# Top-k selection, split-precision attention, RK4 coupled scan and GRU scan

A Trainium2 kernel in raw Bass, and a series of changes to it. Each change is traced through the code, then its result is given.

The kernel first searches a per-batch threshold bit by bit: Vector writes comparison masks, the PE counts them against ones, Scalar copies the counts into `c16`, and the PE totals let Vector decide the next bit. Meanwhile 16 weight pieces are loaded into `STG`, split into a high and a low fp16 part in `HALF`, and stored by the sync queue to the DRAM scratch `W16`. Attention then runs per batch on projection weights reloaded from that scratch, and the results land in `R_T`, the buffer that held the pieces. Finally groups of 8 time steps run an RK4 scan with coupling and, two groups behind, a GRU scan. Every engine has its own stream, and explicit semaphore waits order the streams and the reuse of the shared buffers.

## The inputs

The reference program's inputs, by name, type and shape:

~~~text
x: float32 [4, 512, 512]
fside_BxSx1_0: float32 [4, 512, 1]
cond_2048: float32 [4, 512]
L1_cond_W_emb: float32 [512, 1024]
L1_cond_b_emb: float32 [1024]
L1_cond_g_norm: float32 [512]
L1_cond_W_qkv: float32 [512, 1536]
L1_cond_g_q: float32 [32]
L1_cond_g_k: float32 [32]
L1_cond_W_out: float32 [512, 512]
L2_cond_coupling: float32 [512, 512]
L2_cond_bias: float32 [512]
L3_cond_W_ih: float32 [512, 1536]
L3_cond_W_hh: float32 [512, 1536]
L3_cond_b_ih: float32 [1536]
L3_cond_b_hh: float32 [1536]
~~~

## The kernel

This version passes the check below. Parts that the changes do not touch are left out, as marked.

~~~python
from contextlib import ExitStack
import concourse.bass as bass
from concourse import mybir
F32 = mybir.dt.float32
F16 = mybir.dt.float16
BF16 = mybir.dt.bfloat16
I32 = mybir.dt.int32
ALU = mybir.AluOpType
ACT = mybir.ActivationFunctionType
AX_X = mybir.AxisListType.X
P = 128
NB, T, D = 4, 512, 512
KC = D // P
TC = T // P
NT = NB * TC
S16 = KC * NB
HEADS, DH = 16, 32
TOPK = 5120
DIAGONAL = -3.0e38
C_QKV, C_OUT, C_IH, C_HH, C_CPL, C_ALL = 0, 1536, 2048, 3584, 5120, 5632
W_PIECE = C_ALL // 4
DT, EPSILON, ALPHA, BETA, CLAMP = 0.01, 0.08, 0.7, 0.8, 20.0
C_STAGE = [0.5 * DT, 0.5 * DT, DT, DT / 6.0]
W_SCALE = 128.0
GB = 8
NG = T // GB
LAG = 2
GH_CUT = [0, 0, 32, 64, 96]
GI_CUT = [0, 0] + [min(96, 14 * k) for k in range(1, GB)]
CPL_EARLY = 16
PRE = 19
PRE_AT = [0, 5, 9, 13]
def mixed_scan_kernel(nc, x, side, condT, cond, W_emb, b_emb, g_norm, g_qk, W_all, bias_l2, b_gates, out):
    ctx = ExitStack()
    with ctx:
        def sb(name, shape, dt=F32):
            return ctx.enter_context(nc.sbuf_tensor(name, shape, dt))
        def sem(name):
            return ctx.enter_context(nc.semaphore(name))
        bank = [ctx.enter_context(nc.psum_tensor(f"bank{i}", [P, 512], F32)) for i in range(8)]
        R_X = sb("R_X", [P, 8192])
        R_A = sb("R_A", [P, 12288])
        R_B = sb("R_B", [P, 4096])
        R_T = sb("R_T", [P, (T + 1) * S16])
        R_H = sb("R_H", [P, 6144])
        W_Q = sb("W_Q", [P, 2, KC, 1536], F16)
        W_O = sb("W_O", [P, 2, KC, 512], F16)
        X = R_X[:, :].rearrange("p (b t d) -> p b t d", b=NB, t=TC)
        ADJ = R_A[:, 0:8192].rearrange("p (b t d) -> p b t d", b=NB, t=TC)
        ADJ_B = R_A[:, 0:8192].rearrange("p (b n) -> p b n", b=NB)
        TRUNC = R_A[:, 8192:12288].bitcast(BF16).rearrange("p (b n) -> p b n", b=NB)
        MASK = R_B[:, 0:2048].bitcast(F16).rearrange("p (u n) -> p u n", u=2)
        TB = R_B[:, 2048:4096].rearrange("p (b d) -> p b d", b=NB)
        STG = R_T[:, 0:2 * W_PIECE].rearrange("p (u n) -> p u n", u=2)
        HALF = R_T[:, 2 * W_PIECE:4 * W_PIECE].bitcast(F16).rearrange("p (u h n) -> p u h n", u=2, h=2)
        W_SCALES = R_T[:, 4 * W_PIECE:5 * W_PIECE]
        WE = R_H[:, 0:4096].rearrange("p (k n) -> p k n", k=KC)
        X1T = R_T[:, 0:T * 16].rearrange("p (t c b) -> p t c b", t=T, c=KC)
        X1F = R_T[:, 0:(T + 1) * 16].rearrange("p (t s) -> p t s", t=T + 1)
        W_HH = R_X[:, 0:6144].bitcast(F16).rearrange("p (h k n) -> p h k n", h=2, k=KC)
        W_CP = R_X[:, 6144:8192].bitcast(F16).rearrange("p (h k n) -> p h k n", h=2, k=KC)
        W_IH = R_A[:, 0:6144].bitcast(F16).rearrange("p (h k n) -> p h k n", h=2, k=KC)
        W16 = nc.dram_tensor("w16_scratch", (P, 2, KC, C_ALL), F16, kind="Internal").ap()
        QKD = nc.dram_tensor("qk_scratch", (8, 2, P, T), F16, kind="Internal").ap()
        W16F = W16.rearrange("p h k n -> p h (k n)")
        XN = R_H[:, 0:2048].bitcast(F16).rearrange("p (h k n) -> p h k n", h=2, k=KC)
        OTH = XN
        OT = R_H[:, 2048:4096].rearrange("p (c n) -> p c n", c=KC)
        XB = OT
        QKH = R_H[:, 4096:5120].bitcast(F16).rearrange("p (u h n) -> p u h n", u=2, h=2)
        xnf = R_H[:, 5120:6144].rearrange("p (u n) -> p u n", u=2)
        XH = R_B[:, 0:2048].rearrange("p (t d) -> p t d", t=TC)
        PT = R_B[:, :].rearrange("p (u k n) -> p u k n", u=2, k=KC)
        QS = R_A[:, 0:4096].bitcast(F16).rearrange("p (h n) -> p h n", h=HEADS)
        KS = R_A[:, 4096:8192].bitcast(F16).rearrange("p (h n) -> p h n", h=HEADS)
        V = R_A[:, 8192:12288].rearrange("p (t h e) -> p t h e", t=TC, h=HEADS)
        X1V = R_T[:, 0:T * S16].rearrange("p (t c b) -> p c b t", t=T, c=KC)
        sqf = sb("sqf", [P, 2, 512])
        sd = sb("sd", [P, 2, 512])
# ... lines 80 to 109 left out
        s_par = sem("small_loaded")
        s_we = sem("w_emb_loaded")
        s_tb = sem("cond_loaded")
        s_const = sem("constants_ready")
# ... lines 114 to 121 left out
        s_mused = sem("mask_counted")
        s_c16 = sem("counts_copied")
        s_tot = sem("totals_ready")
        s_add = sem("bit_decided")
        s_key = sem("key_ready")
        s_cand = sem("candidate_ready")
        s_bits = sem("bit_table")
        s_wld = [sem(f"piece_loaded_{u}") for u in range(2)]
        s_whi = sem("piece_hi")
        s_wsc = sem("piece_scaled")
        s_wlo = sem("piece_lo")
        s_wst = [sem(f"piece_stored_{u}") for u in range(2)]
        s_wq = sem("projection_weights")
        s_emb = sem("scale_shift_done")
        s_mod = sem("modulation")
        s_modt = sem("modulation_steps")
        s_x0 = sem("x0_ready")
        s_kv = sem("key_value_constants")
        s_xb = sem("x_rows_copied")
# ... lines 141 to 175 left out
        s_ye = sem("out_projection_read")
        s_x1 = sem("x1_ready")
        cT = sb("cT", [P, S16])
        bl2 = sb("bl2", [P, S16])
        bg24 = sb("bg24", [P, 24])
        BIASB = sb("BIASB", [P, 12, GB * NB])
        ones = sb("ones", [P, GB * NB])
        TT = sb("TT", [P, KC, 2, NB], F16)
        HH = sb("HH", [P, KC, 2, NB], F16)
# ... lines 185 to 219 left out
        Z = sb("Z", [P, 128])
        QP = bank[0][:, 0:S16]
# ... lines 222 to 224 left out
        CPL = bank[1][:, 0:32].rearrange("p (h j b) -> p h j b", h=2, j=KC)
        GHN = bank[2][:, 0:64].rearrange("p (h n b) -> p h n b", h=2, n=8)
        GHZ = bank[5][:, 0:32].rearrange("p (h n b) -> p h n b", h=2, n=4)
        GI = [bank[i][:, 0:256].rearrange("p (n h c) -> p n h c", n=4, h=2) for i in (3, 4, 6)]
        def v4(a):
            return a.rearrange("p (c b) -> p c b", b=NB)
# ... lines 231 to 271 left out
        GH_MM = [(half, k, wblk + j, slot + j)
                 for slot, wblk in ((0, 8), (4, 0), (8, 4)) for half in (1, 0) for j in range(4) for k in range(KC)]
        GI_MM = [(half, k, wblk + j) for wblk in (0, 4, 8) for j in range(4) for half in (1, 0) for k in range(KC)]
        def groups(eng, body):
            for g in range(4):
                body(g, True, g >= 1, g >= LAG, g > LAG)
            with eng.Fori(0, (NG - 4) // 2) as i:
                body(i * 2 + 4, True, True, True, True)
                body(i * 2 + 5, True, True, True, True)
            body(NG, False, True, True, True)
            body(NG + 1, False, False, True, True)
        SPLIT_MM = [(hw, hx, c) for hw, hx in ((0, 0), (0, 1), (1, 0)) for c in range(KC)]
        ST_BANK = [2, 3, 4]
        PROJ_BANK = [0, 1, 5, 2]
        PIECES = 4 * KC
        block = ctx.enter_context(nc.Block())
        @block.tensor
        def _(pe):
            def scan_group(g, rk, gi, gru, tail):
                for k in range(GB):
                    n = g * GB + k
                    m = n - LAG * GB
                    for s in range(4):
                        if rk:
                            pe.wait_ge(s_t1, n * 4 + (s + 1))
                            if not (isinstance(n, int) and n == 0 and s == 0):
                                pe.wait_ge(s_qs, n * 4 + s)
                            low = [(j, c) for j in range(KC) for c in range(KC)]
# ... lines 300 to 345 left out
            pe.wait_ge(s_par, 16 * 7)
            pe.wait_ge(s_we, 16)
            for n in range(8):
                for c in range(KC):
# ... lines 350 to 352 left out
            def count(e, pair, after_unread=False):
                for j in range(2):
                    pe.wait_ge(s_mask, e * 2 + (j + 1))
                    if j == 0 and after_unread:
                        pe.wait_ge(s_c16, e)
                    for t in range(16):
                        mm = pe.matmul(bank[pair][:, j:j + 1], MASK[:, j, t * P:(t + 1) * P], ones16[:, 0:1],
                                       start=(t == 0), stop=(t == 15))
                    mm.then_inc(s_mused, 1)
                pe.wait_ge(s_mused, e * 2 + 2)
                pe.wait_ge(s_c16, e + 1)
                pe.matmul(bank[2 + pair][:, 0:2], ones16[:, 0:P], c16[:, 2 * pair:2 * pair + 2],
                          start=True, stop=True).then_inc(s_tot, 1)
            pe.wait_ge(s_const, 1)
            count(0, 0)
            count(1, 1)
            count(2, 0)
            count(3, 1)
            count(4, 0)
            with pe.Fori(0, 14) as i:
                count(i * 2 + 5, 1)
                count(i * 2 + 6, 0)
            count(33, 0, True)
            with pe.Fori(0, 16) as i:
                count(i * 2 + 34, 1)
                count(i * 2 + 35, 0)
            pe.wait_ge(s_wq, 32)
            pe.wait_ge(s_kv, 2)
            with pe.Fori(0, NB) as b:
                for src, first, ready, read, done in ((XH, 3, s_xhat, s_xnf, s_xT), (XB, 6, s_xb, s_rawE, s_raw)):
                    pe.wait_ge(ready, b * 4 + 4)
# ... lines 384 to 390 left out
                def square_sum(cc):
                    pe.wait_ge(s_sqf, b * 8 + (cc + 1))
                    if cc < 2:
                        pe.wait_ge(s_rawE, b * 4 + 4)
                    else:
                        pe.wait_ge(s_sd, b * 8 + (cc - 1))
                    pe.matmul(bank[6 + cc % 2][:, :], blk32[:, :], sqf[:, cc % 2, :],
                              start=True, stop=True).then_inc(s_ssq, 1)
                def project_v(t):
                    if t < 2:
                        pe.wait_ge(s_xnf, b * 4 + 4)
                    else:
                        pe.wait_ge(s_ve, b * 4 + (t - 1))
                    for i, (hw, hx, c) in enumerate(SPLIT_MM):
                        mm = pe.matmul(bank[3 + t % 2][:, :], XN[:, hx, c, t * P:(t + 1) * P], W_Q[:, hw, c, 1024:1536],
                                       start=(i == 0), stop=(i == 11))
                    mm.then_inc(s_v, 1)
# ... lines 408 to 423 left out
                def logits_rows(h, t):
                    if h % 4 == 0 and t == 0:
                        pe.wait_ge(s_qks[h // 2], b * 48 + 48)
                        pe.wait_ge(s_qks[h // 2 + 1], b * 48 + 48)
                    if h == 0 and t < 2:
                        pe.wait_ge(s_qn, b * 8 + (5 + t))
                    else:
                        pe.wait_ge(s_mx, b * 64 + (4 * h + t - 1))
                    pe.matmul(bank[t % 2][:, :], QS[0:96, h, t * P:(t + 1) * P], KS[0:96, h, :],
                              start=True, stop=True).then_inc(s_a, 1)
                def max_to_row(h):
                    pe.wait_ge(s_mx, b * 64 + (4 * h + 4))
                    if h == 0:
                        pe.wait_ge(s_qn, b * 8 + 7)
                    else:
                        pe.wait_ge(s_mc, b * 16 + h)
                    for t in range(TC):
                        mm = pe.transpose(bank[5][96:128, :].bitcast(F16)[:, t * P:(t + 1) * P], M16[:, h % 2, t, :],
                                          ident16[:, :])
                    mm.then_inc(s_mt, 1)
                def logits_columns(h, t):
                    n = 4 * h + t
                    if t == 0:
                        pe.wait_ge(s_mc, b * 16 + (h + 1))
                    if n == 0:
                        pe.wait_ge(s_qn, b * 8 + 8)
                    elif n < 3:
                        pe.wait_ge(s_ve, b * 4 + 4)
                    else:
                        pe.wait_ge(s_e, b * 64 + (n - 2))
                    pe.matmul(bank[ST_BANK[n % 3]][:, :], KS[:, h, t * P:(t + 1) * P], QS[:, h, :],
                              start=True, stop=True).then_inc(s_st, 1)
                def sum_values(h, t):
                    if t == 0:
                        if h < 2:
                            pe.wait_ge(s_sd, b * 8 + 8)
                            pe.wait_ge(s_ve, b * 4 + 4)
                        else:
                            pe.wait_ge(s_oe, b * 16 + (h - 1))
                    pe.wait_ge(s_e, b * 64 + (4 * h + t + 1))
                    mm = pe.matmul(bank[6 + h % 2][0:64, :], V[:, t, h, :], PT[:, h % 2, t, :],
                                   start=(t == 0), stop=(t == 3))
                    if t == 3:
                        mm.then_inc(s_av, 1)
# ... lines 468 to 499 left out
        def _(act):
            def truncate(i):
                b, t = i // TC, i % TC
                act.wait_ge(s_diag, i + 1)
                act.activation(TRUNC[:, b, t * D:(t + 1) * D],
                               ADJ[:, b, t, :].bitcast(BF16).rearrange("p (n e) -> p e n", e=2)[:, 1, :],
                               ACT.Copy).then_inc(s_trunc, 1)
# ... lines 507 to 543 left out
            for i in range(NT - 6, NT):
                truncate(i)
            def copy_counts(e, pair):
                act.wait_ge(s_mused, e * 2 + 2)
                act.activation(c16[:, 2 * pair:2 * pair + 2], bank[pair][:, 0:2], ACT.Copy).then_inc(s_c16, 1)
            def weight_hi(i, u, first=False):
                act.wait_ge(s_wld[u], i * 16 + 16)
                if not first:
                    act.wait_ge(s_wst[u], i * 16)
                act.activation(HALF[:, u, 0, :], STG[:, u, :], ACT.Copy, scale=W_SCALE).then_inc(s_whi, 1)
            for e in range(2):
                copy_counts(e, e % 2)
            for u in range(2):
                weight_hi(0, u, True)
            for e in range(2, 5):
                copy_counts(e, e % 2)
            with act.Fori(0, 14) as i:
                copy_counts(i * 2 + 5, 1)
                copy_counts(i * 2 + 6, 0)
            copy_counts(33, 0)
            with act.Fori(0, 7) as i:
                for u in range(2):
                    copy_counts(i * 4 + (34 + 2 * u), 1)
                    copy_counts(i * 4 + (35 + 2 * u), 0)
                    weight_hi(i + 1, u)
            for e in range(62, 66):
                copy_counts(e, (e + 1) % 2)
            for i in range(NT):
                act.wait_ge(s_x0, i + 1)
                if i >= 8:
                    act.wait_ge(s_ss, i - 7)
                act.activation(PT[:, i // 4 % 2, i % 4, :], X[:, i // TC, i % TC, :], ACT.Square,
                               accum_out=ssx[:, i:i + 1]).then_inc(s_ss, 1)
            act.wait_ge(s_ss, NT)
            act.wait_ge(s_ye, 4)
            act.activation(stdx[:, :], ssx[:, :], ACT.Sqrt, bias=eps[:, 0:1], scale=1.0 / D).then_inc(s_std, 1)
            act.wait_ge(s_rstd, 1)
            with act.Fori(0, NB) as b:
                for t in range(TC):
                    act.activation(XH[:, t, :], X[:, b, t, :], ACT.Copy,
# ... lines 584 to 590 left out
                for cc in range(10):
                    if cc < 8:
# ... lines 593 to 595 left out
                        act.activation(sqf[:, cc % 2, :], bank[PROJ_BANK[cc % 4]][:, :], ACT.Square,
                                       scale=1.0 / W_SCALE).then_inc(s_sqf, 1)
                    if 1 <= cc <= 8:
                        act.wait_ge(s_ssq, b * 8 + cc)
# ... lines 600 to 608 left out
                    if 4 <= cc < 8:
                        t = cc - 4
                        act.wait_ge(s_v, b * 4 + (t + 1))
                        act.activation(V[:, t, :, 0:DH], bank[3 + t % 2][:, :].rearrange("p (h d) -> p h d", h=HEADS),
                                       ACT.Copy, scale=1.0 / W_SCALE).then_inc(s_ve, 1)
                def attention_hi(c):
                    act.wait_ge(s_ao, b * 4 + (c + 1))
                    act.activation(OTH[:, 0, c, :], OT[:, c, :], ACT.Copy).then_inc(s_oh, 1)
                def read_values(h):
                    g32 = slice(32 * (h % 4), 32 * (h % 4) + 32)
                    act.wait_ge(s_av, b * 16 + (h + 1))
                    if h in (8, 12):
                        act.wait_ge(s_ao, b * 4 + (h // 4 - 1))
                    act.activation(OT[g32, h // 4, :], bank[6 + h % 2][0:32, :], ACT.Copy)
                    act.activation(sd[g32, h // 4 % 2, :], bank[6 + h % 2][32:64, :], ACT.Copy).then_inc(s_oe, 1)
# ... lines 624 to 646 left out
        def _(v):
            def evacuate_gi(g, gate, first):
                src = GI[gate]
                v.wait_ge(s_gim, g * 3 - 2 + gate)
                if gate == 0 and not first:
                    v.wait_ge(s_gic, g - 1)
                v.scalar_tensor_tensor(out=gie[:, :, :], in0=src[:, :, 1, :], scalar=1.0 / W_SCALE,
                                       in1=BIASB[:, 4 * gate:4 * gate + 4, :], op0=ALU.mult, op1=ALU.add).then_inc(s_gie, 1)
                v.wait_ge(s_gie, g * 3 - 2 + gate)
                v.scalar_tensor_tensor(out=GIn[:, 4 * gate:4 * gate + 4, :], in0=src[:, :, 0, :], scalar=1.0 / W_SCALE,
                                       in1=gie[:, :, :], op0=ALU.mult, op1=ALU.add).then_inc(s_gin, 1)
            def tanh_low(count):
                v.wait_ge(s_tf, count)
                v.tensor_tensor(TT[:, :, 1, :], v4(tf[:, :]), TT[:, :, 0, :], ALU.subtract).then_inc(s_t2, 1)
            def gru_n(m, t):
                v.wait_ge(s_rn, m + 1)
                v.tensor_tensor(v4(npre[:, :]), v4(rn[:, :]), GIc[:, 12:16, t * NB:(t + 1) * NB],
                                ALU.add).then_inc(s_np, 1)
# ... lines 665 to 679 left out
            def cubic(count, c, q_s):
                v.wait_ge(s_sq, count)
                return v.scalar_tensor_tensor(out=ncub[:, :], in0=sq[:, :], scalar=c, in1=q_s,
                                              op0=ALU.subtract, op1=ALU.mult)
            def gru_z_half(m, t):
                v.wait_ge(s_ghz, m + 1)
                v.scalar_tensor_tensor(out=v4(zg1[:, :]), in0=GHZ[:, 1], scalar=1.0 / W_SCALE,
                                       in1=GIc[:, 8:12, t * NB:(t + 1) * NB], op0=ALU.mult, op1=ALU.add).then_inc(s_zg1, 1)
            def gru_z(m):
                v.wait_ge(s_zg1, m + 1)
                v.scalar_tensor_tensor(out=v4(zg[:, :]), in0=GHZ[:, 0], scalar=1.0 / W_SCALE,
                                       in1=v4(zg1[:, :]), op0=ALU.mult, op1=ALU.add).then_inc(s_zg, 1)
            def scan_group(g, rk, gi, gru, tail):
                for k in range(GB):
# ... lines 694 to 698 left out
                    def done(ins):
                        ins.then_inc(s_pre, 1)
                        pre[0] = pre[0] + 1
                        return pre[0]
                    for s in range(4):
# ... lines 704 to 760 left out
                        def next_p():
                            v.scalar_tensor_tensor(out=pp[(s + 1) % 4], in0=q_s, scalar=c * EPSILON, in1=gp[:, :],
                                                   op0=ALU.mult, op1=ALU.add)
# ... lines 764 to 779 left out
                        if gi and (k, s) in ((4, 1), (6, 1), (7, 2)):
                            evacuate_gi(g, {4: 0, 6: 1, 7: 2}[k], not gru)
                        if rk:
                            v.wait_ge(s_cp, n * 4 + (s + 1))
                            v.wait_ge(s_pre, b_done)
                            u_done = done(v.scalar_tensor_tensor(out=v4(part[:, :]), in0=CPL[:, 1], scalar=c / W_SCALE,
                                                                 in1=v4(base[:, :]), op0=ALU.mult, op1=ALU.add))
                            v.wait_ge(s_pre, u_done)
                            v.scalar_tensor_tensor(out=v4(QP), in0=CPL[:, 0], scalar=c / W_SCALE,
                                                   in1=v4(part[:, :]), op0=ALU.mult, op1=ALU.add).then_inc(s_q, 1)
                            v.scalar_tensor_tensor(out=v4(qq[(s + 1) % 4]), in0=CPL[:, 0], scalar=c / W_SCALE,
                                                   in1=v4(part[:, :]), op0=ALU.mult, op1=ALU.add).then_inc(s_qs, 1)
                        if gru and s == 3:
# ... lines 793 to 803 left out
            for c in range(KC):
                v.tensor_scalar(mod_b[:, c, :], bank[4][:, (4 + c) * NB:(5 + c) * NB], bemb[:, 4 + c:5 + c], None, ALU.add)
                v.tensor_scalar(mod_a[:, c, :], bank[4][:, c * NB:(c + 1) * NB], bemb[:, c:c + 1], 1.0,
                                ALU.add, ALU.add).then_inc(s_modt, 1)
            v.wait_ge(s_modt, KC)
            for c in range(KC):
                v.tensor_scalar(mod_a[:, c, :], mod_a[:, c, :], gn[:, c:c + 1], None, ALU.mult)
            v.tensor_scalar(gqs[:, :], gqk[:, :], 1.0 / W_SCALE, None, ALU.mult)
            v.wait_ge(s_bits, 1)
            v.tensor_copy(biti[:, :], bitf[:, :])
            v.memset(zero[:, :], 0)
            v.memset(cand[:, :], 0).then_inc(s_cand, 1)
            def compare(e, pair):
                for j in range(2):
                    v.wait_ge(s_cand, 1)
                    if e:
                        v.wait_ge(s_mused, e * 2 + (j - 1))
                    b = 2 * pair + j
                    v.tensor_scalar(MASK[:, j, :], ADJ_B[:, b, :], candf[:, b:b + 1], None, ALU.is_ge).then_inc(s_mask, 1)
            v.wait_ge(s_diag, NT)
            compare(0, 0)
# ... lines 825 to 833 left out
            def decide_bit(e, pair, d, bit):
                two = slice(2 * pair, 2 * pair + 2)
                if not (isinstance(d, int) and d < 4):
                    v.wait_ge(s_key, d - 3)
                v.wait_ge(s_tot, e + 1)
                v.tensor_scalar(addb[:, two], bank[2 + pair][:, 0:2], TOPK - 0.5, bitf[:, bass.ds(bit, 1)], ALU.is_ge,
                                ALU.mult).then_inc(s_add, 1)
                v.wait_ge(s_add, d + 1)
                v.scalar_tensor_tensor(out=cand[:, two], in0=addb[:, two], scalar=biti[:, bass.ds(bit + 1, 1)],
                                       in1=key[:, two], op0=ALU.bitwise_xor, op1=ALU.bitwise_xor).then_inc(s_cand, 1)
            def compare_next(e, pair, d, source, new_bit=True):
                two = slice(2 * pair, 2 * pair + 2)
                for j in range(2):
                    v.wait_ge(s_cand, d + 1)
                    v.wait_ge(s_mused, e * 2 + (j - 1))
                    v.tensor_scalar(MASK[:, j, :], source[:, 2 * pair + j, :], candf[:, 2 * pair + j:2 * pair + j + 1],
                                    None, ALU.is_ge).then_inc(s_mask, 1)
                    if j == 0 and new_bit:
                        v.tensor_tensor(key[:, two], key[:, two], addb[:, two], ALU.bitwise_xor).then_inc(s_key, 1)
            v.wait_ge(s_trunc, NT)
            compare_next(2, 0, 2, TRUNC, False)
            compare_next(3, 1, 2, TRUNC, False)
            decide_bit(2, 0, 2, 0)
            compare_next(4, 0, 3, TRUNC)
            decide_bit(3, 1, 3, 0)
            with v.Fori(0, 7) as i:
                for r in range(2):
                    compare_next(i * 4 + (5 + 2 * r), 1, i * 4 + (4 + 2 * r), TRUNC)
                    decide_bit(i * 4 + (4 + 2 * r), 0, i * 4 + (4 + 2 * r), i * 2 + (1 + r))
                    compare_next(i * 4 + (6 + 2 * r), 0, i * 4 + (5 + 2 * r), TRUNC)
                    decide_bit(i * 4 + (5 + 2 * r), 1, i * 4 + (5 + 2 * r), i * 2 + (1 + r))
            compare_next(33, 0, 32, ADJ_B, False)
            with v.Fori(0, 16) as i:
                compare_next(i * 2 + 34, 1, i * 2 + 32, ADJ_B)
                decide_bit(i * 2 + 33, 0, i * 2 + 32, i + 15)
                compare_next(i * 2 + 35, 0, i * 2 + 33, ADJ_B)
                decide_bit(i * 2 + 34, 1, i * 2 + 33, i + 15)
            v.wait_ge(s_cand, 65)
            for b in range(NB):
                for t in range(TC):
# ... lines 874 to 878 left out
            v.reciprocal(rstd[:, :], stdx[:, :]).then_inc(s_rstd, 1)
            with v.Fori(0, NB) as b:
                for t in range(TC):
                    v.tensor_copy(XB[:, t, :], X[:, b, t, :]).then_inc(s_xb, 1)
# ... lines 883 to 897 left out
                def row_max(h, t):
                    if h >= 2 and t == 0:
                        v.wait_ge(s_mt, b * 16 + (h - 1))
                    v.wait_ge(s_a, b * 64 + (4 * h + t + 1))
                    v.reduce_max(M16[:, h % 2, t, 0:1], bank[t % 2][:, :], AX_X).then_inc(s_mx, 1)
                def invert_sums(c, t):
                    if t == 0:
                        v.wait_ge(s_oe, b * 16 + (4 * c + 4))
                    part_c = sd[:, c % 2, t * P:(t + 1) * P]
                    v.reciprocal(part_c, part_c).then_inc(s_ri, 1)
                def normalise(c):
                    v.wait_ge(s_ri, b * 16 + (4 * c + 4))
                    v.tensor_tensor(OT[:, c, :], OT[:, c, :], sd[:, c % 2, :], ALU.mult).then_inc(s_ao, 1)
# ... lines 911 to 921 left out
                for n in range(KC + 1):
                    if n < KC:
                        v.wait_ge(s_y, b * 4 + (n + 1))
                        if n >= 2:
                            v.wait_ge(s_x1, b * 4 + (n - 1))
                        v.scalar_tensor_tensor(out=qn[:, n % 2, :], in0=bank[PROJ_BANK[n]][:, :], scalar=1.0 / W_SCALE,
                                               in1=OT[:, n, :], op0=ALU.mult, op1=ALU.add).then_inc(s_ye, 1)
                    if n:
                        v.wait_ge(s_ye, b * 4 + (4 + n))
                        v.tensor_tensor(X1V[:, n - 1, b, :], X1V[:, n - 1, b, :], qn[:, (n - 1) % 2, :],
                                        ALU.add).then_inc(s_x1, 1)
            v.memset(ones[:, :], 1.0).then_inc(s_ones, 1)
            v.wait_ge(s_ones, 1)
            for i in range(12):
                v.tensor_scalar(BIASB[:, i, :], ones[:, :], bg24[:, i:i + 1], bg24[:, 12 + i:13 + i] if i < 8 else None,
                                ALU.mult, ALU.add if i < 8 else ALU.bypass)
            for i in range(4):
                v.tensor_scalar(GIc[:, i, :], ones[:, :], bg24[:, 20 + i:21 + i], None, ALU.mult)
            for u in range(2):
                v.memset(dd[:, u, 16:32], EPSILON * ALPHA)
            v.memset(dt6[:, :], DT / 6.0)
            v.memset(X1F[:, T], 0.0)
            v.tensor_copy(zz[0][:, 0:16], cT[:, :])
            v.tensor_copy(zz[0][:, 16:32], cT[:, :])
# ... lines 946 to 953 left out
        def _(pool):
            def update_h(m):
                pool.wait_ge(s_n, m + 1)
                pool.tensor_tensor(hd[:, :], hst[:, :], ng[:, :], ALU.subtract).then_inc(s_hd, 1)
                pool.wait_ge(s_z, m + 1)
                pool.wait_ge(s_hd, m + 1)
                pool.tensor_tensor(zd[:, :], zs[:, :], hd[:, :], ALU.mult).then_inc(s_zd, 1)
                pool.wait_ge(s_zd, m + 1)
                pool.tensor_tensor(hst[:, :], ng[:, :], zd[:, :], ALU.add).then_inc(s_h, 1)
            def add_h(m):
                pool.wait_ge(s_h, m + 2)
                pool.tensor_tensor(X1F[:, m], X1F[:, m], hst[:, :], ALU.add).then_inc(s_o, 1)
            def sum_drive(n, u):
                pool.tensor_tensor(dd[:, u, 0:16], X1F[:, n], bl2[:, :], ALU.add).then_inc(s_dsum, 1)
            def scale_drive(n, u):
                pool.wait_ge(s_dsum, n + 1)
                pool.tensor_tensor(dd6[:, u, :], dd[:, u, :], dt6[:, :], ALU.mult).then_inc(s_dd, 1)
            def scan_group(g, rk, gi, gru, tail):
                for k in range(GB):
# ... lines 973 to 976 left out
                    if after:
                        update_h(m - 1)
                        pool.wait_ge(s_h1, m + 1)
                        pool.tensor_tensor(HH[:, :, 1, :], v4(hst[:, :]), HH[:, :, 0, :], ALU.subtract).then_inc(s_h2, 1)
                    x2 = (rk or (k == 0 and gi)) and not (static and n == 0)
                    t = (k - 1) % GB
                    if x2 and not (static and n == 1):
                        pool.wait_ge(s_xl, n - 1)
                    if x2 and k == 1 and not (static and g == 0):
                        pool.wait_ge(s_xg, g)
                    if rk or x2:
# ... lines 988 to 990 left out
                    if x2:
                        pool.tensor_tensor(x2f[:, :], X1F[:, n - 1], zc[:, 0:16], ALU.add).then_inc(s_xf, 1)
                        pool.tensor_tensor(XGn[:, :, 0, t, :], v4(X1F[:, n - 1]), v4(zc[:, 0:16]),
                                           ALU.add).then_inc(s_xh, 1)
                    if rk:
                        scale_drive(n + 1, (k + 1) % 2)
                    if x2:
                        pool.wait_ge(s_xf, n)
                        pool.wait_ge(s_xh, n)
                        pool.tensor_tensor(XGn[:, :, 1, t, :], v4(x2f[:, :]), XGn[:, :, 0, t, :],
                                           ALU.subtract).then_inc(s_xl, 1)
                        pool.tensor_tensor(X1F[:, n - 1], X1F[:, n - 1], zc[:, 0:16], ALU.add).then_inc(s_x2, 1)
                        if k == 0:
                            pool.wait_ge(s_xl, n)
                            if not (static and g == 1):
                                pool.wait_ge(s_gim, g * 3 - 3)
                            pool.tensor_tensor(XGc[:, :, :, :, :].rearrange("p c h t b -> p (c h t b)"),
                                               XGn[:, :, :, :, :].rearrange("p c h t b -> p (c h t b)"), ones16[:, :],
                                               ALU.mult).then_inc(s_xg, 1)
                    if after:
                        add_h(m - 1)
            for a in (identf, blk32):
                pool.memset(a[:, :], 0.0 if a is identf else 1.0)
            pool.memset(ones16[:, :], 1.0)
            pool.memset(W_SCALES, W_SCALE)
            pool.memset(M16[:, :, :, :], 0.0)
            for j in range(31):
                pool.memset(bitf[:, j:j + 1], float(2 ** (30 - j)))
            pool.memset(bitf[:, 31:32], 0.0).then_inc(s_bits, 1)
            pool.wait_ge(s_bits, 1)
            pool.affine_select(out=identf[:, :], in_=identf[:, :], compare_op=ALU.not_equal, fill=1.0, base=0,
                               pattern=[[-1, P]], channel_multiplier=1).then_inc(s_iota, 1)
            pool.affine_select(out=blk32[:, :], in_=blk32[:, :], compare_op=ALU.is_ge, fill=0.0, base=0,
                               pattern=[[-32, 4], [0, 32]], channel_multiplier=1).then_inc(s_iota, 1)
            pool.wait_ge(s_iota, 2)
            pool.affine_select(out=blk32[:, :], in_=blk32[:, :], compare_op=ALU.is_ge, fill=0.0, base=31,
                               pattern=[[32, 4], [0, 32]], channel_multiplier=-1)
            pool.tensor_copy(ident16[:, :], identf[:, :]).then_inc(s_const, 1)
            for i in range(NT):
                b, t = i // TC, i % TC
                pool.wait_ge(s_adj, i + 1)
                a = ADJ[:, b, t, t * P:(t + 1) * P]
                pool.affine_select(out=a, in_=a, compare_op=ALU.not_equal, fill=DIAGONAL, base=0,
                                   pattern=[[-1, P]], channel_multiplier=1).then_inc(s_diag, 1)
            with pool.Fori(0, PIECES // 2) as i:
                for u in range(2):
                    pool.wait_ge(s_whi, i * 2 + (u + 1))
                    pool.tensor_tensor(STG[:, u, :], STG[:, u, :], W_SCALES, ALU.mult).then_inc(s_wsc, 1)
                    pool.wait_ge(s_wsc, i * 2 + (u + 1))
                    pool.tensor_tensor(HALF[:, u, 1, :], STG[:, u, :], HALF[:, u, 0, :], ALU.subtract).then_inc(s_wlo, 1)
            pool.wait_ge(s_wlo, PIECES)
            pool.wait_ge(s_x0, NT)
            pool.memset(KS[96:128, :, :], -1.0).then_inc(s_kv, 1)
            pool.wait_ge(s_kv, 1)
            pool.memset(V[:, :, :, DH:2 * DH], 1.0).then_inc(s_kv, 1)
            with pool.Fori(0, NB) as b:
                for c in range(KC):
                    pool.wait_ge(s_xnh, b * 4 + (c + 1))
                    pool.tensor_tensor(XN[:, 1, c, :], xnf[:, c % 2, :], XN[:, 0, c, :], ALU.subtract).then_inc(s_xn, 1)
                for cc in range(8):
                    pool.wait_ge(s_qh, b * 8 + (cc + 1))
                    if cc >= 2:
                        pool.wait_ge(s_qst[cc % 2], b * 128 + (cc // 2) * 32)
                    pool.tensor_tensor(QKH[:, cc % 2, 1, :], qn[:, cc % 2, :], QKH[:, cc % 2, 0, :],
                                       ALU.subtract).then_inc(s_ql, 1)
                for c in range(KC):
                    pool.wait_ge(s_oh, b * 4 + (c + 1))
                    pool.tensor_tensor(OTH[:, 1, c, :], OT[:, c, :], OTH[:, 0, c, :], ALU.subtract).then_inc(s_ol, 1)
            pool.wait_ge(s_prep, 1)
            pool.wait_ge(s_x1, 16)
            pool.wait_ge(s_h1, 1)
            pool.tensor_tensor(HH[:, :, 1, :], v4(hst[:, :]), HH[:, :, 0, :], ALU.subtract).then_inc(s_h2, 1)
            pool.tensor_copy(hd[:, :], hst[:, :]).then_inc(s_h, 1)
            sum_drive(0, 0)
            scale_drive(0, 0)
            groups(pool, scan_group)
            update_h(T - 1)
            add_h(T - 1)
        @block.sync
        def _(sp):
            for b in range(NB):
                sp.dma_start(X[:, b], x[b].rearrange("(t p) d -> p t d", p=P)).then_inc(sx[b], 16)
                if b == 0:
                    sp.dma_start(sideT[:, :], side).then_inc(s_par, 16)
                    sp.dma_start(cT[:, :], condT).then_inc(s_par, 16)
                    sp.dma_start(bemb[:, :], b_emb).then_inc(s_par, 16)
                    sp.dma_start(gn[:, :], g_norm).then_inc(s_par, 16)
                    sp.dma_start(gqk[:, :], g_qk).then_inc(s_par, 16)
                    sp.dma_start(bl2[:, :], bias_l2).then_inc(s_par, 16)
                    sp.dma_start(bg24[:, :], b_gates).then_inc(s_par, 16)
                    sp.dma_start(TB, cond.partition_broadcast(P)).then_inc(s_tb, 16)
            sp.dma_start(WE, W_emb.rearrange("(k p) n -> p k n", p=P)).then_inc(s_we, 16)
            def load_piece(i, u):
                sp.dma_start(STG[:, u, :], W_all[:, bass.ds((i * 2 + u) * W_PIECE, W_PIECE)]).then_inc(s_wld[u], 16)
            def store_piece(i, u):
                sp.wait_ge(s_wlo, i * 2 + (u + 1))
                sp.dma_start(W16F[:, :, bass.ds((i * 2 + u) * W_PIECE, W_PIECE)], HALF[:, u]).then_inc(s_wst[u], 16)
            for u in range(2):
                load_piece(0, u)
            with sp.Fori(0, PIECES // 2 - 1) as i:
                for u in range(2):
                    store_piece(i, u)
                    load_piece(i + 1, u)
            for u in range(2):
                store_piece(PIECES // 2 - 1, u)
            for u in range(2):
                sp.wait_ge(s_wst[u], 16 * PIECES // 2)
            sp.dma_start(W_Q[:, :, :, :], W16[:, :, :, C_QKV:C_OUT]).then_inc(s_wq, 16)
            sp.dma_start(W_O[:, :, :, :], W16[:, :, :, C_OUT:C_IH]).then_inc(s_wq, 16)
            with sp.Fori(0, NB) as b:
                for cc in range(9):
                    if cc < 8:
# ... lines 1103 to 1108 left out
                        for r, half in enumerate(((0, 1, 0), (0, 0, 1))[lc % 2]):
                            sp.dma_start((QS, KS)[lc % 2][32 * r:32 * r + 32, 4 * (lc // 2):4 * (lc // 2) + 4, :],
                                         QKD[lc, half].rearrange("(g p) n -> p g n", g=4)).then_inc(s_qks[lc], 16)
            sp.wait_ge(s_xhat, NT)
            sp.wait_ge(s_xb, NT)
            sp.dma_start(W_CP, W16[:, :, :, C_CPL:C_ALL]).then_inc(s_wl, 16)
            sp.dma_start(W_HH, W16[:, :, :, C_HH:C_CPL]).then_inc(s_wl, 16)
            sp.wait_ge(s_av, NB * HEADS)
            sp.dma_start(W_IH, W16[:, :, :, C_IH:C_HH]).then_inc(s_wl, 16)
            with sp.Fori(0, NG) as j:
                sp.wait_ge(s_o, j * GB + GB)
                sp.dma_start(out[:, bass.ds(j * GB, GB), :], X1F[:, bass.ds(j * GB, GB), :]).then_inc(s_out, 16)
            sp.wait_ge(s_out, 16 * NG)
_ORDER = ["x", "side", "condT", "cond", "W_emb", "b_emb", "g_norm", "g_qk", "W_all", "bias_l2", "b_gates"]
def kernel(x, fside_BxSx1_0, cond_2048, L1_cond_W_emb, L1_cond_b_emb, L1_cond_g_norm, L1_cond_W_qkv, L1_cond_g_q,
           L1_cond_g_k, L1_cond_W_out, L2_cond_coupling, L2_cond_bias, L3_cond_W_ih, L3_cond_W_hh, L3_cond_b_ih,
           L3_cond_b_hh):
    import numpy as np
    import concourse.bacc as bacc
    from concourse.bass_utils import run_bass_kernel_spmd
    def columns(a):
        return np.asarray(a).reshape(-1, P).T
    cond = np.asarray(cond_2048)
    w_all = np.concatenate([np.asarray(L1_cond_W_qkv), np.asarray(L1_cond_W_out), np.asarray(L3_cond_W_ih),
                            np.asarray(L3_cond_W_hh), np.asarray(L2_cond_coupling).T], axis=1)
    arrays = {
        "x": np.asarray(x),
        "side": np.asarray(fside_BxSx1_0).reshape(NB * TC, P).T,
        "condT": cond.reshape(NB, KC, P).transpose(2, 1, 0).reshape(P, S16),
        "cond": cond,
        "W_emb": np.asarray(L1_cond_W_emb),
        "b_emb": columns(L1_cond_b_emb),
        "g_norm": columns(L1_cond_g_norm),
        "g_qk": np.stack([np.tile(np.asarray(L1_cond_g_q), P // DH), np.tile(np.asarray(L1_cond_g_k), P // DH)], axis=1),
        "W_all": w_all.reshape(KC, P, C_ALL).transpose(1, 0, 2).reshape(P, KC * C_ALL),
        "bias_l2": np.repeat(columns(L2_cond_bias), NB, axis=1),
        "b_gates": np.concatenate([columns(L3_cond_b_ih), columns(L3_cond_b_hh)], axis=1),
    }
    arrays = {k: np.ascontiguousarray(a) for k, a in arrays.items()}
    nc = bacc.Bacc("TRN2", target_bir_lowering=False, num_devices=1)
    args = [nc.dram_tensor(f"in_{k}", arrays[k].shape, mybir.dt.from_np(arrays[k].dtype), kind="ExternalInput").ap()
            for k in _ORDER]
    out = nc.dram_tensor("out_x", (P, T, S16), F32, kind="ExternalOutput").ap()
    mixed_scan_kernel(nc, *args, out)
    r = run_bass_kernel_spmd(nc, [{f"in_{k}": a for k, a in arrays.items()}], core_ids=[0])
    got = np.asarray(r.results[0]["out_x"]).reshape(P, T, KC, NB)
    return np.ascontiguousarray(got.transpose(3, 1, 2, 0).reshape(NB, T, D))
~~~

## The check

Each version is built for the chip and then run in the instruction-level simulator with its race detector on. The run must end, and the outputs must be finite and agree with the reference within bounds. A version can fail by a data race (a PSUM bank conflict among them), a semaphore race, a deadlock, NaN or inf, wrong values, a read of memory that it has not written, or a refusal by the build. The simulator fills memory that was never written with NaN and refuses most reads of bytes that still belong to an earlier tile.

## Change 1, to the kernel above

~~~diff
--- before.py
+++ after.py
@@ -30,7 +30,7 @@
 CPL_EARLY = 16
 PRE = 19
 PRE_AT = [0, 5, 9, 13]
-def mixed_scan_kernel(nc, x, side, condT, cond, W_emb, b_emb, g_norm, g_qk, W_all, bias_l2, b_gates, out):
+def mixed_scan_kernel(nc, x, side, condT, cond, W_emb, b_emb, g_norm, g_qk, W_all, bias_l2, b_gates, out, dbg=None):
     ctx = ExitStack()
     with ctx:
         def sb(name, shape, dt=F32):
@@ -53,7 +53,6 @@
         TB = R_B[:, 2048:4096].rearrange("p (b d) -> p b d", b=NB)
         STG = R_T[:, 0:2 * W_PIECE].rearrange("p (u n) -> p u n", u=2)
         HALF = R_T[:, 2 * W_PIECE:4 * W_PIECE].bitcast(F16).rearrange("p (u h n) -> p u h n", u=2, h=2)
-        W_SCALES = R_T[:, 4 * W_PIECE:5 * W_PIECE]
         WE = R_H[:, 0:4096].rearrange("p (k n) -> p k n", k=KC)
         X1T = R_T[:, 0:T * 16].rearrange("p (t c b) -> p t c b", t=T, c=KC)
         X1F = R_T[:, 0:(T + 1) * 16].rearrange("p (t s) -> p t s", t=T + 1)
@@ -128,7 +127,6 @@
         s_bits = sem("bit_table")
         s_wld = [sem(f"piece_loaded_{u}") for u in range(2)]
         s_whi = sem("piece_hi")
-        s_wsc = sem("piece_scaled")
         s_wlo = sem("piece_lo")
         s_wst = [sem(f"piece_stored_{u}") for u in range(2)]
         s_wq = sem("projection_weights")
@@ -359,6 +357,7 @@
                         mm = pe.matmul(bank[pair][:, j:j + 1], MASK[:, j, t * P:(t + 1) * P], ones16[:, 0:1],
                                        start=(t == 0), stop=(t == 15))
                     mm.then_inc(s_mused, 1)
+                mm2 = None
                 pe.wait_ge(s_mused, e * 2 + 2)
                 pe.wait_ge(s_c16, e + 1)
                 pe.matmul(bank[2 + pair][:, 0:2], ones16[:, 0:P], c16[:, 2 * pair:2 * pair + 2],
@@ -557,17 +556,17 @@
                 weight_hi(0, u, True)
             for e in range(2, 5):
                 copy_counts(e, e % 2)
-            with act.Fori(0, 14) as i:
-                copy_counts(i * 2 + 5, 1)
-                copy_counts(i * 2 + 6, 0)
+            with act.Fori(0, 7) as i:
+                copy_counts(i * 4 + 5, 1)
+                copy_counts(i * 4 + 6, 0)
+                weight_hi(i + 1, 0)
+                copy_counts(i * 4 + 7, 1)
+                copy_counts(i * 4 + 8, 0)
+                weight_hi(i + 1, 1)
             copy_counts(33, 0)
-            with act.Fori(0, 7) as i:
-                for u in range(2):
-                    copy_counts(i * 4 + (34 + 2 * u), 1)
-                    copy_counts(i * 4 + (35 + 2 * u), 0)
-                    weight_hi(i + 1, u)
-            for e in range(62, 66):
-                copy_counts(e, (e + 1) % 2)
+            with act.Fori(0, 16) as i:
+                copy_counts(i * 2 + 34, 1)
+                copy_counts(i * 2 + 35, 0)
             for i in range(NT):
                 act.wait_ge(s_x0, i + 1)
                 if i >= 8:
@@ -850,17 +849,24 @@
                                     None, ALU.is_ge).then_inc(s_mask, 1)
                     if j == 0 and new_bit:
                         v.tensor_tensor(key[:, two], key[:, two], addb[:, two], ALU.bitwise_xor).then_inc(s_key, 1)
+            def weight_lo(i, u):
+                v.wait_ge(s_whi, i * 2 + (u + 1))
+                v.scalar_tensor_tensor(out=HALF[:, u, 1, :], in0=STG[:, u, :], scalar=W_SCALE, in1=HALF[:, u, 0, :],
+                                       op0=ALU.mult, op1=ALU.subtract).then_inc(s_wlo, 1)
             v.wait_ge(s_trunc, NT)
             compare_next(2, 0, 2, TRUNC, False)
             compare_next(3, 1, 2, TRUNC, False)
             decide_bit(2, 0, 2, 0)
             compare_next(4, 0, 3, TRUNC)
+            weight_lo(0, 0)
+            weight_lo(0, 1)
             decide_bit(3, 1, 3, 0)
             with v.Fori(0, 7) as i:
                 for r in range(2):
                     compare_next(i * 4 + (5 + 2 * r), 1, i * 4 + (4 + 2 * r), TRUNC)
                     decide_bit(i * 4 + (4 + 2 * r), 0, i * 4 + (4 + 2 * r), i * 2 + (1 + r))
                     compare_next(i * 4 + (6 + 2 * r), 0, i * 4 + (5 + 2 * r), TRUNC)
+                    weight_lo(i + 1, r)
                     decide_bit(i * 4 + (5 + 2 * r), 1, i * 4 + (5 + 2 * r), i * 2 + (1 + r))
             compare_next(33, 0, 32, ADJ_B, False)
             with v.Fori(0, 16) as i:
@@ -1012,7 +1018,6 @@
             for a in (identf, blk32):
                 pool.memset(a[:, :], 0.0 if a is identf else 1.0)
             pool.memset(ones16[:, :], 1.0)
-            pool.memset(W_SCALES, W_SCALE)
             pool.memset(M16[:, :, :, :], 0.0)
             for j in range(31):
                 pool.memset(bitf[:, j:j + 1], float(2 ** (30 - j)))
@@ -1032,13 +1037,6 @@
                 a = ADJ[:, b, t, t * P:(t + 1) * P]
                 pool.affine_select(out=a, in_=a, compare_op=ALU.not_equal, fill=DIAGONAL, base=0,
                                    pattern=[[-1, P]], channel_multiplier=1).then_inc(s_diag, 1)
-            with pool.Fori(0, PIECES // 2) as i:
-                for u in range(2):
-                    pool.wait_ge(s_whi, i * 2 + (u + 1))
-                    pool.tensor_tensor(STG[:, u, :], STG[:, u, :], W_SCALES, ALU.mult).then_inc(s_wsc, 1)
-                    pool.wait_ge(s_wsc, i * 2 + (u + 1))
-                    pool.tensor_tensor(HALF[:, u, 1, :], STG[:, u, :], HALF[:, u, 0, :], ALU.subtract).then_inc(s_wlo, 1)
-            pool.wait_ge(s_wlo, PIECES)
             pool.wait_ge(s_x0, NT)
             pool.memset(KS[96:128, :, :], -1.0).then_inc(s_kv, 1)
             pool.wait_ge(s_kv, 1)
~~~

The low half of each weight piece is now computed by one Vector instruction, `weight_lo`, instead of two Pool instructions, and the Scalar engine's looped `weight_hi` calls move into the earlier counting loop. Two things are to be checked: whether the waits among `weight_hi`, `weight_lo`, `store_piece` and `load_piece` form no cycle with the counting steps, and whether `STG` and `HALF` are reused only after their last readers finish.

In trip i, `weight_lo(i + 1, r)` waits for `s_whi` at 2i+r+3. Scalar issues that `weight_hi` after `copy_counts(i * 4 + 6, 0)` for r=0 or `copy_counts(i * 4 + 8, 0)` for r=1, whose masks come from the `compare_next` just ahead of `weight_lo` on Vector. `weight_hi` also needs 16(i+2) on `s_wld[r]` and 16(i+1) on `s_wst[r]`. The sync queue supplies both once `s_wlo` reaches 2i+r+1, raised by `weight_lo(i, r)` earlier on Vector. The `weight_hi` calls of pieces 0 and 1 stand behind `copy_counts` 0 and 1 and wait for their first loads alone. Each wait leads to earlier work, and the 2 + 14 `weight_lo` calls bring `s_wlo` to 16, so there is no cycle.

`STG[:, u, :]` is read by `weight_hi`, then by `weight_lo`, which waits for the former's completion. The reload follows `sp.wait_ge(s_wlo, i * 2 + (u + 1))`, behind both readers. `HALF[:, u]` is read last by its store. The next `weight_hi` waits for that store's `s_wst[u]` count, and `weight_lo` follows it through `s_whi`, so both halves are rewritten after their last reader.

Verdict: it passes the check.

Result: the version passed the check.

## Change 2, on top of change 1

~~~diff
--- before.py
+++ after.py
@@ -53,6 +53,7 @@
         TB = R_B[:, 2048:4096].rearrange("p (b d) -> p b d", b=NB)
         STG = R_T[:, 0:2 * W_PIECE].rearrange("p (u n) -> p u n", u=2)
         HALF = R_T[:, 2 * W_PIECE:4 * W_PIECE].bitcast(F16).rearrange("p (u h n) -> p u h n", u=2, h=2)
+        W_SCALES = R_T[:, 4 * W_PIECE:5 * W_PIECE]
         WE = R_H[:, 0:4096].rearrange("p (k n) -> p k n", k=KC)
         X1T = R_T[:, 0:T * 16].rearrange("p (t c b) -> p t c b", t=T, c=KC)
         X1F = R_T[:, 0:(T + 1) * 16].rearrange("p (t s) -> p t s", t=T + 1)
@@ -127,6 +128,7 @@
         s_bits = sem("bit_table")
         s_wld = [sem(f"piece_loaded_{u}") for u in range(2)]
         s_whi = sem("piece_hi")
+        s_wsc = sem("piece_scaled")
         s_wlo = sem("piece_lo")
         s_wst = [sem(f"piece_stored_{u}") for u in range(2)]
         s_wq = sem("projection_weights")
@@ -849,24 +851,17 @@
                                     None, ALU.is_ge).then_inc(s_mask, 1)
                     if j == 0 and new_bit:
                         v.tensor_tensor(key[:, two], key[:, two], addb[:, two], ALU.bitwise_xor).then_inc(s_key, 1)
-            def weight_lo(i, u):
-                v.wait_ge(s_whi, i * 2 + (u + 1))
-                v.scalar_tensor_tensor(out=HALF[:, u, 1, :], in0=STG[:, u, :], scalar=W_SCALE, in1=HALF[:, u, 0, :],
-                                       op0=ALU.mult, op1=ALU.subtract).then_inc(s_wlo, 1)
             v.wait_ge(s_trunc, NT)
             compare_next(2, 0, 2, TRUNC, False)
             compare_next(3, 1, 2, TRUNC, False)
             decide_bit(2, 0, 2, 0)
             compare_next(4, 0, 3, TRUNC)
-            weight_lo(0, 0)
-            weight_lo(0, 1)
             decide_bit(3, 1, 3, 0)
             with v.Fori(0, 7) as i:
                 for r in range(2):
                     compare_next(i * 4 + (5 + 2 * r), 1, i * 4 + (4 + 2 * r), TRUNC)
                     decide_bit(i * 4 + (4 + 2 * r), 0, i * 4 + (4 + 2 * r), i * 2 + (1 + r))
                     compare_next(i * 4 + (6 + 2 * r), 0, i * 4 + (5 + 2 * r), TRUNC)
-                    weight_lo(i + 1, r)
                     decide_bit(i * 4 + (5 + 2 * r), 1, i * 4 + (5 + 2 * r), i * 2 + (1 + r))
             compare_next(33, 0, 32, ADJ_B, False)
             with v.Fori(0, 16) as i:
@@ -1018,6 +1013,7 @@
             for a in (identf, blk32):
                 pool.memset(a[:, :], 0.0 if a is identf else 1.0)
             pool.memset(ones16[:, :], 1.0)
+            pool.memset(W_SCALES, W_SCALE)
             pool.memset(M16[:, :, :, :], 0.0)
             for j in range(31):
                 pool.memset(bitf[:, j:j + 1], float(2 ** (30 - j)))
@@ -1037,6 +1033,12 @@
                 a = ADJ[:, b, t, t * P:(t + 1) * P]
                 pool.affine_select(out=a, in_=a, compare_op=ALU.not_equal, fill=DIAGONAL, base=0,
                                    pattern=[[-1, P]], channel_multiplier=1).then_inc(s_diag, 1)
+            with pool.Fori(0, PIECES // 2) as i:
+                for u in range(2):
+                    pool.wait_ge(s_whi, i * 2 + (u + 1))
+                    pool.tensor_tensor(STG[:, u, :], STG[:, u, :], W_SCALES, ALU.mult).then_inc(s_wsc, 1)
+                    pool.wait_ge(s_wsc, i * 2 + (u + 1))
+                    pool.tensor_tensor(HALF[:, u, 1, :], STG[:, u, :], HALF[:, u, 0, :], ALU.subtract).then_inc(s_wlo, 1)
             pool.wait_ge(s_x0, NT)
             pool.memset(KS[96:128, :, :], -1.0).then_inc(s_kv, 1)
             pool.wait_ge(s_kv, 1)
@@ -1056,6 +1058,8 @@
                     pool.tensor_tensor(OTH[:, 1, c, :], OT[:, c, :], OTH[:, 0, c, :], ALU.subtract).then_inc(s_ol, 1)
             pool.wait_ge(s_prep, 1)
             pool.wait_ge(s_x1, 16)
+            if dbg is not None:
+                pool.wait_ge(s_we, 32)
             pool.wait_ge(s_h1, 1)
             pool.tensor_tensor(HH[:, :, 1, :], v4(hst[:, :]), HH[:, :, 0, :], ALU.subtract).then_inc(s_h2, 1)
             pool.tensor_copy(hd[:, :], hst[:, :]).then_inc(s_h, 1)
@@ -1113,6 +1117,10 @@
             sp.dma_start(W_HH, W16[:, :, :, C_HH:C_CPL]).then_inc(s_wl, 16)
             sp.wait_ge(s_av, NB * HEADS)
             sp.dma_start(W_IH, W16[:, :, :, C_IH:C_HH]).then_inc(s_wl, 16)
+            if dbg is not None:
+                sp.wait_ge(s_x1, 16)
+                sp.dma_start(dbg, X1F[:, 0:T]).then_inc(s_we, 16)
+                sp.wait_ge(s_we, 32)
             with sp.Fori(0, NG) as j:
                 sp.wait_ge(s_o, j * GB + GB)
                 sp.dma_start(out[:, bass.ds(j * GB, GB), :], X1F[:, bass.ds(j * GB, GB), :]).then_inc(s_out, 16)
~~~

The low halves return from the Vector engine to Pool with `W_SCALES` and `s_wsc`, without a closing wait on `s_wlo`, and an optional `dbg` dump is added. Two things are to be checked: whether every later access to `R_T` and Pool's `KS` memset are ordered without a wait for `s_wlo` to reach `PIECES`, and whether Pool scales `STG` in place only after `weight_hi` has read it.

The sixteenth `s_wlo` releases `store_piece(PIECES // 2 - 1, u)` for u=1; the sync queue then waits for 128 on each `s_wst[u]` before loading `W_Q` and `W_O`, and `pe.wait_ge(s_wq, 32)` holds the projections that feed `R_T` later. That side is ordered.

On Pool, the last subtraction into `HALF[:, u, 1, :]` is preceded by a wait for `s_wsc` at 16, which covers the scaling but not the subtraction. Between it and `pool.memset(KS[96:128, :, :], -1.0)` stands one line, `pool.wait_ge(s_x0, NT)`. The counting ahead of x0 carries the piece chain to `weight_hi(7, 1)`, whose 112 on `s_wst[1]` covers `s_wlo` 14. The Trainium skill's GPSIMD Engine Reference says consecutive Pool instructions are no barrier between Q7 cores. The 128-partition subtraction has core 6 on partitions 96-111. The memset names 32 partitions starting at 96, and its split over the cores cannot be taken to match: the kernel puts `pool.wait_ge(s_kv, 1)` between it and the 128-partition memset of `V`, which shares no bytes with `KS`. Where the splits differ, two cores can write those partitions at once, a race although the bytes differ.

Scaling in place is ordered by `pool.wait_ge(s_whi, i * 2 + (u + 1))`, but the memset is already unordered.

Verdict: it fails with a data race.

Result: the version failed with a data race.

~~~text
RaceCondition: Serialization hazard (Pool instruction with Q7 core 6 writing SBUF partitions 96-111 then Pool instruction with Q7 core 0 writing SBUF partitions 96-111): the earlier instruction is Pool instruction #102 and engine Pool is only synchronized with Pool instructions through #101 when the current instruction issues; two Q7 cores both reading, or both writing, the same 16 SBUF partitions at the same time can corrupt data and hang the Pool engine (seen on trn2 hardware). Make the Pool engine wait for the earlier instruction's completion before it issues the current one.
Earlier instruction:
[cut]
~~~

## Change 3, on top of change 1

~~~diff
--- before.py
+++ after.py
@@ -53,6 +53,7 @@
         TB = R_B[:, 2048:4096].rearrange("p (b d) -> p b d", b=NB)
         STG = R_T[:, 0:2 * W_PIECE].rearrange("p (u n) -> p u n", u=2)
         HALF = R_T[:, 2 * W_PIECE:4 * W_PIECE].bitcast(F16).rearrange("p (u h n) -> p u h n", u=2, h=2)
+        W_SCALES = R_T[:, 4 * W_PIECE:5 * W_PIECE]
         WE = R_H[:, 0:4096].rearrange("p (k n) -> p k n", k=KC)
         X1T = R_T[:, 0:T * 16].rearrange("p (t c b) -> p t c b", t=T, c=KC)
         X1F = R_T[:, 0:(T + 1) * 16].rearrange("p (t s) -> p t s", t=T + 1)
@@ -127,6 +128,7 @@
         s_bits = sem("bit_table")
         s_wld = [sem(f"piece_loaded_{u}") for u in range(2)]
         s_whi = sem("piece_hi")
+        s_wsc = sem("piece_scaled")
         s_wlo = sem("piece_lo")
         s_wst = [sem(f"piece_stored_{u}") for u in range(2)]
         s_wq = sem("projection_weights")
@@ -357,7 +359,6 @@
                         mm = pe.matmul(bank[pair][:, j:j + 1], MASK[:, j, t * P:(t + 1) * P], ones16[:, 0:1],
                                        start=(t == 0), stop=(t == 15))
                     mm.then_inc(s_mused, 1)
-                mm2 = None
                 pe.wait_ge(s_mused, e * 2 + 2)
                 pe.wait_ge(s_c16, e + 1)
                 pe.matmul(bank[2 + pair][:, 0:2], ones16[:, 0:P], c16[:, 2 * pair:2 * pair + 2],
@@ -849,24 +850,17 @@
                                     None, ALU.is_ge).then_inc(s_mask, 1)
                     if j == 0 and new_bit:
                         v.tensor_tensor(key[:, two], key[:, two], addb[:, two], ALU.bitwise_xor).then_inc(s_key, 1)
-            def weight_lo(i, u):
-                v.wait_ge(s_whi, i * 2 + (u + 1))
-                v.scalar_tensor_tensor(out=HALF[:, u, 1, :], in0=STG[:, u, :], scalar=W_SCALE, in1=HALF[:, u, 0, :],
-                                       op0=ALU.mult, op1=ALU.subtract).then_inc(s_wlo, 1)
             v.wait_ge(s_trunc, NT)
             compare_next(2, 0, 2, TRUNC, False)
             compare_next(3, 1, 2, TRUNC, False)
             decide_bit(2, 0, 2, 0)
             compare_next(4, 0, 3, TRUNC)
-            weight_lo(0, 0)
-            weight_lo(0, 1)
             decide_bit(3, 1, 3, 0)
             with v.Fori(0, 7) as i:
                 for r in range(2):
                     compare_next(i * 4 + (5 + 2 * r), 1, i * 4 + (4 + 2 * r), TRUNC)
                     decide_bit(i * 4 + (4 + 2 * r), 0, i * 4 + (4 + 2 * r), i * 2 + (1 + r))
                     compare_next(i * 4 + (6 + 2 * r), 0, i * 4 + (5 + 2 * r), TRUNC)
-                    weight_lo(i + 1, r)
                     decide_bit(i * 4 + (5 + 2 * r), 1, i * 4 + (5 + 2 * r), i * 2 + (1 + r))
             compare_next(33, 0, 32, ADJ_B, False)
             with v.Fori(0, 16) as i:
@@ -1018,6 +1012,7 @@
             for a in (identf, blk32):
                 pool.memset(a[:, :], 0.0 if a is identf else 1.0)
             pool.memset(ones16[:, :], 1.0)
+            pool.memset(W_SCALES, W_SCALE)
             pool.memset(M16[:, :, :, :], 0.0)
             for j in range(31):
                 pool.memset(bitf[:, j:j + 1], float(2 ** (30 - j)))
@@ -1037,6 +1032,13 @@
                 a = ADJ[:, b, t, t * P:(t + 1) * P]
                 pool.affine_select(out=a, in_=a, compare_op=ALU.not_equal, fill=DIAGONAL, base=0,
                                    pattern=[[-1, P]], channel_multiplier=1).then_inc(s_diag, 1)
+            with pool.Fori(0, PIECES // 2) as i:
+                for u in range(2):
+                    pool.wait_ge(s_whi, i * 2 + (u + 1))
+                    pool.tensor_tensor(STG[:, u, :], STG[:, u, :], W_SCALES, ALU.mult).then_inc(s_wsc, 1)
+                    pool.wait_ge(s_wsc, i * 2 + (u + 1))
+                    pool.tensor_tensor(HALF[:, u, 1, :], STG[:, u, :], HALF[:, u, 0, :], ALU.subtract).then_inc(s_wlo, 1)
+            pool.wait_ge(s_wlo, PIECES)
             pool.wait_ge(s_x0, NT)
             pool.memset(KS[96:128, :, :], -1.0).then_inc(s_kv, 1)
             pool.wait_ge(s_kv, 1)
~~~

The low halves move from Vector's `weight_lo` back to two Pool instructions using `W_SCALES` and `s_wsc`, while `weight_hi` stays in the earlier counting loop. Two things are to be checked: whether each `weight_hi` in that loop can get its `s_wld` and `s_wst` counts without waiting on later counting steps, and whether Pool scales `STG` in place only after `weight_hi` has read it.

Scalar's `weight_hi(i + 1, u)` waits for 16(i+2) on `s_wld[u]` and 16(i+1) on `s_wst[u]`. The sync queue supplies both once `store_piece(i, u)` sees `s_wlo` at 2i+u+1. That count comes from Pool's subtraction, whose waits are `s_whi` and `s_wsc` at 2i+u+1, and `s_whi` was raised there by `weight_hi(i, u)`, earlier on Scalar. Pool has reached this loop in time: the first copied counts rest on `compare(0, 0)`, which follows `v.wait_ge(s_diag, NT)`, the count of Pool's 16 selects ahead of the loop. The chain never needs a later counting step.

Pool's scaling follows `pool.wait_ge(s_whi, i * 2 + (u + 1))`, the completion of the activation that read `STG`. The subtraction waits for `s_wsc`, and `STG` is reloaded only behind `s_wlo`. `W_SCALES`, columns 5632 to 7039 of `R_T`, lies beyond `HALF` and is filled before Pool's wait on `s_bits`. After 8 trips `pool.wait_ge(s_wlo, PIECES)` requires all 16 subtractions to complete, so the `KS[96:128, :, :]` memset overlaps none of them.

Verdict: it passes the check.

Result: the version passed the check.

## Change 4, to the kernel above

~~~diff
--- before.py
+++ after.py
@@ -1012,7 +1012,6 @@
             for a in (identf, blk32):
                 pool.memset(a[:, :], 0.0 if a is identf else 1.0)
             pool.memset(ones16[:, :], 1.0)
-            pool.memset(W_SCALES, W_SCALE)
             pool.memset(M16[:, :, :, :], 0.0)
             for j in range(31):
                 pool.memset(bitf[:, j:j + 1], float(2 ** (30 - j)))
~~~

The change deletes the Pool instruction `pool.memset(W_SCALES, W_SCALE)` from the setup and keeps everything else. Two things are to be checked: whether every element of `W_SCALES` holds 128.0 when Pool multiplies `STG[:, u, :]` by it, and whether the remaining setup instructions up to the increment of `s_bits` still order every buffer that Pool reads later.

`W_SCALES` is `R_T[:, 4 * W_PIECE:5 * W_PIECE]`, and `W_PIECE` is 5632 // 4 = 1408, so it covers columns 5632 to 7039. `STG` covers columns 0 to 2815 and `HALF` 2816 to 5631, so loading and splitting pieces stops just short of it. The views `X1F` and `X1V` also span these columns, but attention fills them after `pe.wait_ge(s_wq, 32)`, which needs all 16 pieces stored first.

The deleted memset was what put 128.0 there. In trip 0 with u=0 Pool passes its wait for `s_whi` at 1 and issues `pool.tensor_tensor(STG[:, u, :], STG[:, u, :], W_SCALES, ALU.mult)`. Its second input is 1408 columns of `R_T` on 128 partitions that have never been written. Whatever that memory holds would scale the piece before its low half is taken.

The remaining memsets of `identf`, `blk32`, `ones16`, `M16` and `bitf` end with the one that raises `s_bits`. Each Q7 core works in order and completion needs all eight, so `pool.wait_ge(s_bits, 1)` covers them. The order holds, but the multiplication still reads unwritten memory.

Verdict: it reads memory that it has not written, or goes out of bounds.

Result: the version read memory that it had not written, or went out of bounds.

~~~text
RuntimeError: Attempt to read data for sbuf tensor R_T (id: 9) accessed memory that's uninitialized
~~~
